# A change to a kernel

A Trainium2 kernel in raw Bass. Each change is traced through the code before it is run; then its result is given, and at the end why.

## The inputs

From the reference program:

~~~python
kernel_name = 'mk_decoder_preln_d4_seqx_r4_181b19'
~~~

The reference program's inputs, by name, type and shape:

~~~text
x: float32 [2, 512, 256]
ctx_1024: float32 [2, 1024, 256]
fside_BxSxS2_0: float32 [2, 512, 1024]
mask_BxS2_if1: int32 [2, 1024]
mask_BxSxS2_ik1: int32 [2, 512, 1024]
L0_attn_ln1_w: float32 [256]
L0_attn_ln1_b: float32 [256]
L0_attn_conv_w: float32 [256, 1, 4]
L0_attn_conv_b: float32 [256]
L0_attn_qk_w: float32 [256, 256]
L0_attn_v_w: float32 [256, 256]
L0_attn_g_w: float32 [256, 256]
L0_attn_g_b: float32 [256]
L0_attn_o_w: float32 [256, 256]
L0_attn_onorm_w: float32 [256]
L0_attn_onorm_b: float32 [256]
L0_attn_gamma_attn: float32 [16, 1, 1]
L0_attn_ln2_w: float32 [256]
L0_attn_ln2_b: float32 [256]
L0_attn_gate_w: float32 [1024, 256]
L0_attn_up_w: float32 [1024, 256]
L0_attn_down_w: float32 [256, 1024]
L0_attn_gamma1: float32 [256]
L0_attn_gamma2: float32 [256]
L0_ffn_A: float32 [6, 100, 16]
L0_ffn_B: float32 [6, 16, 256]
L0_ffn_w_gate: float32 [256, 6]
L0_ffn_wt_w: float32 [256, 256]
L0_ffn_wt_b: float32 [256]
L0_ffn_wd_w: float32 [256, 256]
L0_ffn_wd_b: float32 [256]
L0_ffn_scale: float32 [1]
L1_attn_time_mix_k: float32 [256]
L1_attn_time_mix_v: float32 [256]
L1_attn_time_mix_r: float32 [256]
L1_attn_W_k: float32 [256, 256]
L1_attn_W_v: float32 [256, 256]
L1_attn_W_r: float32 [256, 256]
L1_attn_W_o: float32 [256, 256]
L1_attn_time_decay: float32 [256]
L1_attn_time_first: float32 [256]
L1_xattn_W0: float32 [256, 256]
L1_xattn_W1: float32 [256, 256]
L1_ffn_w1: float32 [1024, 256]
L1_ffn_b1: float32 [1024]
L1_ffn_w2: float32 [256, 1024]
L1_ffn_b2: float32 [256]
L2_attn_w_qkv: float32 [3072, 256]
L2_attn_w_proj: float32 [256, 1024]
L2_attn_b_proj: float32 [256]
L2_xattn_wq_k: float32 [256, 256]
L2_xattn_wq_b: float32 [256]
L2_xattn_wk_k: float32 [256, 256]
L2_xattn_wk_b: float32 [256]
L2_xattn_wv_k: float32 [256, 256]
L2_xattn_wv_b: float32 [256]
L2_xattn_wo_k: float32 [256, 256]
L2_xattn_wo_b: float32 [256]
L2_ffn_Win: float32 [256, 64]
L2_ffn_bin_: float32 [64]
L2_ffn_W1: float32 [64, 16]
L2_ffn_b1: float32 [64, 16]
L2_ffn_W2: float32 [64, 16]
L2_ffn_b2: float32 [64]
L2_ffn_Wout: float32 [64, 256]
L2_ffn_bout: float32 [256]
L3_attn_W_attn: float32 [256, 768]
L3_attn_b_attn: float32 [768]
L3_attn_W_proj: float32 [256, 256]
L3_attn_b_proj: float32 [256]
L3_attn_temperature: float32 [1]
L3_xattn_Wq: float32 [1024, 256]
L3_xattn_bq: float32 [1024]
L3_xattn_Wk: float32 [1024, 256]
L3_xattn_bk: float32 [1024]
L3_xattn_Wv: float32 [1024, 256]
L3_xattn_bv: float32 [1024]
L3_xattn_Wo: float32 [256, 1024]
L3_xattn_bo: float32 [256]
L3_ffn_W1: float32 [1024, 256]
L3_ffn_b1: float32 [1024]
L3_ffn_W2: float32 [256, 1024]
L3_ffn_b2: float32 [256]
~~~

## The kernel

This version passes the check below. Parts that the changes do not touch are left out, as marked.

~~~python
from contextlib import ExitStack, contextmanager
import numpy as np
from concourse import bass, mybir
from concourse.alu_op_type import AluOpType as OP
ACT = mybir.ActivationFunctionType
AX = mybir.AxisListType
F32 = mybir.dt.float32
BF16 = mybir.dt.bfloat16
I32 = mybir.dt.int32
B, S, D, S2 = 2, 512, 256, 1024
NT = B * S
P = 128
DC = D // P
FF = 1024
FC = FF // P
H = 16
E_, L_, R_ = 6, 100, 16
LN_EPS = 1e-5
BIG = 1e30
FMIN = float(np.finfo(np.float32).min)
ROUND = 12582912.0
FX = 4096.0
FXMAX = 8 * FX - 1
HALF = 0.49998
# ... lines 25 to 28 left out
          "L1_attn_time_first", "L1_ffn_b2", "L2_attn_b_proj", "L2_xattn_wo_b", "L2_ffn_bout",
          "L3_attn_b_proj", "L3_xattn_bo", "L3_ffn_b2"]
VEC1024 = ["L1_ffn_b1", "L2_ffn_b1", "L3_ffn_b1"]
VCOL, _n = {}, 0
for _v in VEC256:
    VCOL[_v] = _n
    _n += 2
for _v in VEC1024:
    VCOL[_v] = _n
    _n += 8
for _v in ("L2_ffn_bin_", "L2_ffn_b2", "L0_ffn_scale", "L3_attn_temperature"):
    VCOL[_v] = _n
    _n += 1
NVEC = _n
MHA = {
    "L2_attn": dict(groups=8, heads=2, rows=64, dh=64, keys=S, causal=False, kind="fixed"),
    "L2_xattn": dict(groups=4, heads=4, rows=32, dh=16, keys=S2, causal=False, kind="grouped"),
    "L3_attn": dict(groups=4, heads=4, rows=32, dh=16, keys=S, causal=True, kind="alibi"),
    "L3_xattn": dict(groups=8, heads=2, rows=64, dh=64, keys=S, causal=True, kind="causal"),
}
class Tok:
    def __init__(self, ch, n, loop):
        self.ch, self.n, self.loop = ch, n, loop
class Chan:
    def __init__(self, nc, ctx, name, step=1):
        self.sem, self.step, self.n, self.name = ctx.enter_context(nc.semaphore(name)), step, 0, name
class Loop:
    def __init__(self, i, trips, start):
        self.i, self.trips, self.start, self.open, self.per = i, trips, start, True, None
class Prog:
    def __init__(self, nc, ctx, aps, counts, seen):
        self.nc, self.ctx, self.a = nc, ctx, aps
        self.pe, self.dve, self.act, self.pool, self.sp = nc.tensor, nc.vector, nc.scalar, nc.gpsimd, nc.sync
        self.c = {n: Chan(nc, ctx, "s_" + n) for n in ("pe", "dve", "act", "pool")}
        self.loop, self.waited = None, {}
        self.counts, self.seen = counts, seen
        self.dma_chans = []
    def mark(self, eng, ins):
        ch = self.c[eng]
        ins.then_inc(ch.sem, 1)
        ch.n += 1
        return Tok(ch, ch.n, self.loop)
    def E(self, ins):
        return self.mark("pe", ins)
    def V(self, ins):
        return self.mark("dve", ins)
    def A(self, ins):
        return self.mark("act", ins)
    def G(self, ins):
        return self.mark("pool", ins)
    def dma_chan(self, name):
        ch = Chan(self.nc, self.ctx, "d_" + name, 16)
        self.dma_chans.append(ch)
        return ch
    def dma(self, ch, out, in_, eng=None):
        (eng or self.sp).dma_start(out, in_).then_inc(ch.sem, 16)
        ch.n += 16
        return Tok(ch, ch.n, self.loop)
    def W(self, eng, *toks):
        flat, todo = {}, list(toks)
        while todo:
            t = todo.pop()
            if isinstance(t, (list, tuple)):
                todo += t
            elif t is not None:
                flat.setdefault(t.ch.name, []).append(t)
        for name, ts in flat.items():
            for t in sorted(ts, key=lambda t: -t.n):
                if t.loop is not None and t.loop.open:
                    value, key = t.n + t.loop.i * self.counts[t.loop.name][name], t.n
                elif t.loop is not None:
                    value = t.n + (t.loop.trips - 1) * t.loop.per[name]
                    key = value
                else:
                    value = key = t.n
                k = (id(eng), name)
                if key <= self.waited.get(k, 0):
                    continue
                self.waited[k] = key
                eng.wait_ge(t.ch.sem, value)
    def now(self, *names):
        return [Tok(self.c[n], self.c[n].n, self.loop) for n in names if self.c[n].n]
    def plain(self, eng, name):
        if self.loop is not None:
            eng.wait_ge(self.c[name].sem, 1)
    def meet(self, *dma):
        toks = self.now("pe", "dve", "act", "pool")
        for eng in (self.pe, self.dve, self.act, self.pool, self.sp):
            self.W(eng, toks, *dma)
    @contextmanager
    def fori(self, name, trips):
        self.meet()
        every = list(self.c.values()) + self.dma_chans
        start = {ch.name: ch.n for ch in every}
        self.counts.setdefault(name, {})
        with self.nc.Fori(0, trips) as i:
            loop = Loop(i, trips, start)
            loop.name = name
            for ch in every:
                self.counts[name].setdefault(ch.name, 0)
            self.loop, self.waited = loop, {}
            for eng in (self.pe, self.dve, self.act, self.pool, self.sp):
                for n in ("pe", "dve", "act", "pool"):
                    ch = self.c[n]
                    if self.counts[name][ch.name]:
                        eng.wait_ge(ch.sem, start[ch.name] + i * self.counts[name][ch.name])
            yield i
            per = {ch.name: ch.n - start[ch.name] for ch in every}
        self.seen[name] = {k: v for k, v in per.items() if v}
        loop.per, loop.open = per, False
        for ch in every:
            ch.n = start[ch.name] + trips * per[ch.name]
        self.loop, self.waited = None, {}
        self.meet()
def view(t, off, *dims):
    n = int(np.prod(dims))
    ap = t[:, off:off + n]
    if len(dims) == 1:
        return ap
    names = "abcd"[:len(dims)]
    pat = "p (" + " ".join(names) + ") -> p " + " ".join(names)
    return ap.rearrange(pat, **{k: v for k, v in zip(names[1:], dims[1:])})
def decoder(nc, a, stages, counts, seen):
    ctx = ExitStack()
    with ctx:
        def sb(name, cols, dt=F32):
            return ctx.enter_context(nc.sbuf_tensor(name, [P, cols], dt))
        g = Prog(nc, ctx, a, counts, seen)
        g.X = view(sb("resid", DC * NT), 0, DC, NT)
        g.Hn = view(sb("normed", DC * NT), 0, DC, NT)
        g.ctxK = view(sb("ctx_keys", 16 * D), 0, 16, D)
        g.ctxT = view(sb("ctx_feat", DC * B * S2), 0, DC, B * S2)
        g.WA = sb("arena_a", 8192)
        g.WB = sb("arena_b", 8192)
        g.work = sb("work", 19 * 1024)
        g.wst = sb("head_weights", 3 * DC * P + P + 8)
        g.vec = sb("vecs", NVEC)
        g.one = sb("mean_matrix", P)
        g.iden = sb("identity", P)
        g.small = sb("small", 256)
        g.ps = ctx.enter_context(nc.psum_tensor("ps", [P, 4096], F32))
        g.ring = [None] * 4
        g.ring_i = 0
        g.d_in = g.dma_chan("in")
        g.d_ctx = g.dma_chan("ctx")
        g.d_w = g.dma_chan("w")
        g.d_w2 = g.dma_chan("w2")
        g.d_st = g.dma_chan("stage")
        g.d_out = g.dma_chan("out")
        g.dma(g.d_in, g.vec[:, :], a["vecs"])
        g.dma(g.d_in, g.iden[:, :], a["ident"])
        t_in = g.dma(g.d_in, g.X, a["xT"].rearrange("(c p) t -> p c t", p=P))
        g.dma(g.d_ctx, g.ctxK, a["ctx_keys"].rearrange("(k p) d -> p k d", p=P), nc.scalar)
        g.t_ctx = g.dma(g.d_ctx, g.ctxT, a["ctxT"].rearrange("(c p) t -> p c t", p=P), nc.scalar)
        g.V(nc.vector.memset(g.one[:, :], 1.0 / D))
        const = sb("constants", 3)
        g.eps, g.ln15, g.e9 = (const[:, j:j + 1] for j in range(3))
        for ap, value in ((g.eps, LN_EPS), (g.ln15, 15 * float(np.log(2.0))), (g.e9, 1e-9)):
            g.V(nc.vector.memset(ap, value))
        g.meet(t_in, g.t_ctx)
        g.resid = [t_in, t_in]
        for s in stages:
            STAGES[s](g)
            g.meet()
            g.ring = [None] * 4
        t_out = g.dma(g.d_out, a["out"].rearrange("(c p) t -> p c t", p=P), g.X)
        g.W(nc.sync, t_out)
def vcol(g, name, c=0):
    return g.vec[:, VCOL[name] + c:VCOL[name] + c + 1]
def slot(g):
    i = g.ring_i
    g.ring_i = (i + 1) % 4
    g.W(g.pe, g.ring[i])
    return i, g.ps[:, i * 1024:(i + 1) * 1024]
def half(n):
    return slice(n * S, (n + 1) * S)
def layernorm(g, src, dst, ready, sq, tmp, w=None, b=None, put=None):
# ... lines 206 to 209 left out
    for n in range(B):
        g.W(g.pe, ready[n])
        for c in range(DC):
            mm = g.pe.matmul(mean[:, half(n)], one, src[:, c, half(n)], start=c == 0, stop=c == DC - 1)
        t1.append(g.E(mm))
    t2 = []
    for n in range(B):
        g.W(g.dve, t1[n], ready[n])
        for c in range(DC):
            t = g.V(g.dve.tensor_tensor(dst[:, c, half(n)], src[:, c, half(n)], mean[:, half(n)], OP.subtract))
        t2.append(t)
    g.ring[im] = t2[-1]
    t3 = []
    for n in range(B):
        g.W(g.act, t2[n])
        t3.append(g.A(g.act.activation(sq[:, :, half(n)], dst[:, :, half(n)], ACT.Square)))
    t4 = []
    for n in range(B):
        g.W(g.pe, t3[n])
        for c in range(DC):
            mm = g.pe.matmul(var[:, half(n)], one, sq[:, c, half(n)], start=c == 0, stop=c == DC - 1)
        t4.append(g.E(mm))
    t6 = []
    for n in range(B):
        g.W(g.act, t4[n])
        t5 = g.A(g.act.activation(tmp[:, half(n)], var[:, half(n)], ACT.Ln, bias=g.eps))
        g.W(g.act, t5)
        t6.append(g.A(g.act.activation(tmp[:, half(n)], tmp[:, half(n)], ACT.Exp, scale=-0.5)))
    g.ring[iv] = t6[-1]
    out = []
    for n in range(B):
        g.W(g.dve, t6[n])
        for c in range(DC):
            last = w is None
            o = put(c, n) if last and put is not None else dst[:, c, half(n)]
            t = g.V(g.dve.tensor_tensor(o, dst[:, c, half(n)], tmp[:, half(n)], OP.mult))
            if not last:
                g.W(g.dve, t)
                o = put(c, n) if put is not None else dst[:, c, half(n)]
                t = g.V(g.dve.tensor_scalar(o, dst[:, c, half(n)], vcol(g, w, c), vcol(g, b, c), OP.mult, OP.add))
        out.append(t)
    return tuple(out)
def project(g, wT, src, kts, mts, evac, ready, src_ap=None):
    out = []
    for m in range(mts):
        i, ps = slot(g)
        for n in range(B):
            g.W(g.pe, ready[n] if isinstance(ready, tuple) else ready)
            for k in range(kts):
                rhs = src_ap(k, n) if src_ap else src[:, k, half(n)]
                mm = g.pe.matmul(ps[:, half(n)], wT[:, k, m * P:(m + 1) * P], rhs, start=k == 0, stop=k == kts - 1)
        t = g.E(mm)
        g.ring[i] = evac(m, ps, t)
        out.append(g.ring[i])
    return out
def add_resid(g, bias=None, scale=None):
    toks = []
    def evac(m, ps, t):
        g.W(g.dve, t)
        if bias is None:
            t = g.V(g.dve.tensor_tensor(g.X[:, m, :], ps, g.X[:, m, :], OP.add))
        else:
            t = g.V(g.dve.scalar_tensor_tensor(out=g.X[:, m, :], in0=ps, scalar=vcol(g, bias, m),
                                               in1=g.X[:, m, :], op0=OP.add, op1=OP.add))
        g.resid = [t, t]
        return t
    return evac
def load(g, ch, dst, src, *after):
    g.W(g.sp, *after)
    return g.dma(ch, dst, src)
def l0_attn(g):
    a = g.a
    A, Bt, w = g.WA, g.WB, g.work
    tw = load(g, g.d_w, A[:, :], a["w_l0_attn"])
    W = {n: view(A, i * 512, 2, 256) for i, n in enumerate(("qk", "v", "g", "o"))}
# ... lines 285 to 289 left out
    K = 1024
# ... lines 291 to 298 left out
    t1 = layernorm(g, g.X, hin, g.resid, sq, tmp)
    z = g.G(g.pool.memset(hpad[:, :, :, 0:3], 0.0))
    t2 = layernorm(g, hin, g.Hn, t1, sq, tmp, "L0_attn_ln1_w", "L0_attn_ln1_b",
                   put=lambda c, n: hpad[:, c, n, 3:])
    g.W(g.dve, z)
    tx = []
    for c in range(DC):
# ... lines 306 to 308 left out
        for j in range(1, 4):
            g.W(g.dve, t)
            t = g.V(g.dve.scalar_tensor_tensor(out=xc[:, c], in0=hpad[:, c, :, j:j + S], scalar=vcol(g, f"cw{j}", c),
                                               in1=xc[:, c], op0=OP.mult, op1=OP.add))
        tx.append(t)
    t = g.V(g.dve.memset(ones, 1.0))
    g.W(g.dve, t)
    td = []
    for c in range(DC):
# ... lines 318 to 321 left out
        g.W(g.dve, t)
        td.append(t)
    t = g.V(g.dve.tensor_scalar(rdec, dec, 1e-6, None, OP.add))
    g.W(g.dve, t)
# ... lines 326 to 328 left out
    def ev_qk(m, ps, t):
        g.W(g.act, t)
        g.A(g.act.activation(kk[:, m, :], ps, ACT.Copy))
        return g.A(g.act.activation(sq[:, m, :], ps, ACT.Square))
    tq = project(g, W["qk"], xcf, DC, DC, ev_qk, tx[-1])
    def ev_v(m, ps, t):
        g.W(g.act, t)
        return g.A(g.act.activation(v[:, m, :], ps, ACT.Copy))
    tv = project(g, W["v"], xcf, DC, DC, ev_v, tx[-1])
    for m in range(DC):
        i, ps = slot(g)
        g.W(g.pe, tq[m])
        for n in range(B):
            mm = g.pe.matmul(ps[:, half(n)], blk, sq[:, m, half(n)], start=True, stop=True)
        t = g.E(mm)
        g.W(g.dve, t)
        t = g.V(g.dve.tensor_scalar(tmp, ps, 1e-24, None, OP.max))
        g.ring[i] = t
        g.W(g.act, t)
        t = g.A(g.act.activation(tmp, tmp, ACT.Ln, scale=2.0 ** 30))
# ... lines 349 to 353 left out
    def ev_g(m, ps, t):
        g.W(g.act, t)
        return g.A(g.act.activation(gate[:, m, :], ps, ACT.Sigmoid, bias=vcol(g, "L0_attn_g_b", m)))
# ... lines 357 to 379 left out
    def ev_o(m, ps, t):
        g.W(g.act, t)
        return g.A(g.act.activation(ao[:, m, :], ps, ACT.Copy))
# ... lines 383 to 392 left out
    sil = [view(w, 15 * K, NT), view(w, 16 * K, NT)]
    ts = [None, None]
    th = None
    for m in range(FC):
        def ev_gate(_, ps, t):
            g.W(g.act, t, ts[m % 2])
            g.tsil = g.A(g.act.activation(sil[m % 2], ps, ACT.Silu))
            return g.tsil
        def ev_up(_, ps, t):
            g.W(g.dve, t, g.tsil)
            ts[m % 2] = g.V(g.dve.tensor_tensor(hid[:, m, :], ps, sil[m % 2], OP.mult))
            return ts[m % 2]
        project(g, Wg[:, :, m * P:(m + 1) * P], h2, DC, 1, ev_gate, tn)
        th = project(g, Wu[:, :, m * P:(m + 1) * P], h2, DC, 1, ev_up, tn)[0]
    def ev_d(m, ps, t):
        g.W(g.dve, t)
        t = g.V(g.dve.scalar_tensor_tensor(out=x2[:, m, :], in0=ps, scalar=vcol(g, "L0_attn_gamma2", m),
                                           in1=x2[:, m, :], op0=OP.mult, op1=OP.add))
        g.W(g.dve, t)
        t2 = g.V(g.dve.tensor_tensor(g.X[:, m, :], g.X[:, m, :], x2[:, m, :], OP.add))
        g.resid = [t2, t2]
        return t
# ... lines 415 to 444 left out
        g.ring[i] = t
        g.resid[b] = t
def l0_ffn(g):
# ... lines 448 to 452 left out
    WT, WD = view(Bt, 3500, 2, D), view(Bt, 4100, 2, D)
# ... lines 454 to 487 left out
    PT = view(w, 3 * K, E_, NT)
# ... lines 489 to 524 left out
        g.ring[i] = te
# ... lines 526 to 576 left out
def l1_attn(g):
# ... lines 578 to 580 left out
    W = {n: view(Bt, i * 512, 2, 256) for i, n in enumerate(("k", "v", "r", "o"))}
# ... lines 582 to 600 left out
    flat = {n: x.rearrange("p c b s -> p c (b s)") for n, x in mixed.items()}
    g.W(g.pe, tw)
    def copy_to(dst, func=ACT.Copy):
        def ev(m, ps, t):
            g.W(g.act, t)
            return g.A(g.act.activation(dst[:, m, :], ps, func))
        return ev
# ... lines 608 to 626 left out
    sp, sn = view(A, 4200, 2, B, S), view(g.WB, 4200 - 100, 2, B, S)
# ... lines 628 to 630 left out
    def clamp_exp(dst, t):
        g.W(g.dve, t)
        t = g.V(g.dve.tensor_scalar(dst, dst, -30.0, None, OP.max))
        g.W(g.act, t)
        return g.A(g.act.activation(dst, dst, ACT.Exp))
    te = []
    for c in range(DC):
        p0, p1 = pb[:, c, :, 0:S], pb[:, c, :, 1:]
        t = g.V(g.dve.scalar_tensor_tensor(out=sp[:, c], in0=p0, scalar=vcol(g, "L1_attn_time_decay", c),
                                           in1=p1, op0=OP.add, op1=OP.subtract))
        t1_ = g.V(g.dve.tensor_tensor(sn[:, c], kb[:, c], p1, OP.subtract))
        te.append(clamp_exp(sp[:, c], t))
        te.append(clamp_exp(sn[:, c], t1_))
        t = g.V(g.dve.tensor_scalar(uk[:, c], kb[:, c], vcol(g, "L1_attn_time_first", c), None, OP.add))
        g.W(g.dve, t)
# ... lines 646 to 648 left out
        t1_ = g.V(g.dve.tensor_tensor(sc[:, c], uk[:, c], mx[:, c], OP.subtract))
        te.append(clamp_exp(so[:, c], t))
        te.append(clamp_exp(sc[:, c], t1_))
    g.W(g.dve, te, tv)
    for c in range(DC):
        t = g.V(g.dve.tensor_tensor(sn[:, c], sn[:, c], vb[:, c], OP.mult))
        g.W(g.dve, t)
        for b in range(B):
            tq = g.V(g.dve.tensor_tensor_scan(qb[:, c, b, 1:], sp[:, c, b], sn[:, c, b], 0.0, OP.mult, OP.add))
        t = g.V(g.dve.tensor_tensor(mx[:, c], so[:, c], sc[:, c], OP.add))
        g.W(g.act, t)
# ... lines 660 to 672 left out
def l1_xattn(g):
# ... lines 674 to 676 left out
    W = [view(Bt, 0, 2, D), view(Bt, 512, 2, D)]
# ... lines 678 to 680 left out
    u = view(w, 3 * K, 2, NT)
    tu = list(layernorm(g, g.X, u, g.resid, sq, tmp))
    g.W(g.dve, tmk)
    tmk = g.V(g.dve.tensor_scalar(madd, mraw, 0.0, FMIN, OP.is_equal, OP.mult))
    key = view(w, 5 * K, 2, NT)
    prob = [view(w, (7 + j) * K, S2) for j in range(4)]
    PT = [view(w, 11 * K, 8, S), view(w, 15 * K, 8, S)]
# ... lines 688 to 691 left out
    for hop in range(2):
        def ev(m, ps, t):
            g.W(g.act, t)
            return g.A(g.act.activation(key[:, m, :], ps, ACT.Copy))
        tk = project(g, W[hop], u, DC, DC, ev, tuple(tu))
        g.W(g.pe, tk)
        for b in range(B):
            for qt in range(4):
# ... lines 700 to 702 left out
                for hf in range(2):
                    for c in range(DC):
                        mm = g.pe.matmul(ps[:, half(hf)], key[:, c, q0:q0 + P],
                                         g.ctxT[:, c, b * S2 + hf * S:b * S2 + (hf + 1) * S], start=c == 0, stop=c == 1)
                t = g.E(mm)
                nm, su, rs = (sm[:, o + j:o + j + 1] for o in (0, 8, 16))
                g.W(g.dve, t, pfree[j])
                t = g.ring[i] = g.V(g.dve.tensor_tensor_reduce(prob[j], ps, madd[:, b, :], -1.0, BIG * 3e8, OP.add,
                                                               OP.min, nm))
                g.W(g.act, t)
# ... lines 713 to 722 left out
                g.W(g.act, t, ptfree[b])
                tpt = g.ring[i] = g.A(g.act.activation(PT[b][:, :, qt * P:(qt + 1) * P],
                                                       ps.rearrange("p (k t) -> p k t", k=8), ACT.Copy))
                n_u += 1
# ... lines 727 to 733 left out
            g.W(g.dve, t)
            t = g.ring[i] = g.V(g.dve.tensor_tensor(u[:, :, half(b)], ps.rearrange("p (c s) -> p c s", c=2),
                                                    u[:, :, half(b)], OP.add))
            tu[b] = t
# ... lines 738 to 740 left out
def quantize(g, src, dst, tmp, sc, ready, engine=None):
    am, s, inv, al = (sc[:, i:i + 1] for i in range(4))
    g.W(g.dve, ready)
    t = g.V(g.dve.tensor_reduce(am, src, AX.X, OP.max, apply_absolute_value=True))
    g.W(g.pool, t)
    t = g.G(g.pool.partition_all_reduce(al, am, P, bass.bass_isa.ReduceOp.max))
    g.W(g.dve, t)
    t = g.V(g.dve.tensor_scalar(s, al, 1e-6, 1.0 / 127, OP.max, OP.mult))
# ... lines 749 to 777 left out
    def ev1(m, ps, t):
        g.W(g.act, t, tb1)
        return g.A(g.act.activation(hid[:, m, :], ps, ACT.Gelu, scale=ss[:, 0:1], bias=b1s[:, m:m + 1]))
# ... lines 781 to 791 left out
    def ev2(m, ps, t):
        g.W(g.dve, t)
        t = g.V(g.dve.tensor_scalar(o[:, m, :], ps, ss[:, 1:2], b2s[:, m:m + 1], OP.mult, OP.add))
        g.W(g.dve, t)
        t2 = g.V(g.dve.tensor_tensor(g.X[:, m, :], g.X[:, m, :], o[:, m, :], OP.add))
        g.resid = [t2, t2]
        return t
    project(g, W2q.rearrange("p (c f) -> p c f", c=FC), hidq.rearrange("p (c t) -> p c t", c=FC), FC, DC, ev2,
            [tq, tw2])
def mha(g, name):
    a, w, K = g.a, g.work, 1024
    cf = MHA[name]
    kind, nh, rows, keys = cf["kind"], cf["heads"], cf["rows"], cf["keys"]
    cross = name.endswith("xattn")
    nk = keys // P
    src = g.ctxT if cross else g.Hn
    kstride = S2 if cross else S
    q = [view(w, h * K, NT) for h in range(nh)]
    kT = view(w, 4 * K, B, keys)
    v = view(w, 6 * K, B, nk, P)
    NP = 3
    prob = [view(w, (8 + j) * K, keys) for j in range(NP)]
    PT = [view(w, (11 + 4 * j) * K, nh, nk, P) for j in range(2)]
# ... lines 815 to 817 left out
    sm = view(g.small, 0, 64)
    fixed = kind == "fixed"
    A, Bt = g.WA, g.WB
    fx = [view(A, o, K) for o in (0, K, 2 * K, 3 * K, 6 * K, 7 * K)] if fixed else None
    oT = view(A, 0, 8, NT) if not fixed and kind != "grouped" else None
    if fixed:
        oT = view(Bt, 0, 8, NT)
        sgn = [view(A, 4096 + j * 512, 512) for j in range(2)]
        nint = [view(A, 5120 + j * 512, 512).bitcast(I32) for j in range(2)]
    if kind == "grouped":
        G = view(A, 0, B, 4, S2)
        NEG = view(Bt, 0, B, 4, S2)
# ... lines 830 to 837 left out
        oT = None
    if kind in ("alibi", "causal"):
        rel = view(Bt, 0, S)
        tr = load(g, g.d_w, rel, a["rel" if kind == "alibi" else "causal"])
        g.W(g.dve, tr)
        g.W(g.pool, tr)
        if kind == "alibi":
            slopes = g.wst[:, 768 + P + 2:768 + P + 2 + nh]
            bias = [view(Bt, (1 + h) * S, S) for h in range(nh)]
    zero = []
    g.meet()
    for h in range(nh):
        zero.append(g.G(g.pool.memset(q[h], 0.0)))
    if kind == "grouped":
        oT = None
    scale = {"fixed": 1.0, "grouped": 0.25, "alibi": 0.25, "causal": 0.125}[kind]
    if kind == "alibi":
        rt = view(g.small, 100, 1)
        t = g.V(g.dve.reciprocal(rt, vcol(g, "L3_attn_temperature")))
        g.W(g.dve, t)
        t = g.V(g.dve.tensor_scalar(rt, rt, 0.25, None, OP.mult))
        g.W(g.dve, t)
        scale = rt
    wsrc = a["w_" + name]
    if kind == "grouped":
        oT = g.ctxK.rearrange("p k d -> p (k d)").rearrange("p (g t) -> p g t", t=NT)
    with g.fori(name, cf["groups"]) as gi:
        g.ring = [None] * 4
        g.ring_i = 0
        tw = g.dma(g.d_st, g.wst[:, 0:768], wsrc[gi])
        tw = g.dma(g.d_st, bqk, a["bqk_" + name][gi])
        tw = g.dma(g.d_st, bv, a["bv_" + name][gi].partition_broadcast(P))
        if kind == "alibi":
            tw = g.dma(g.d_st, slopes, a["slopes"][gi].partition_broadcast(P))
        for e in (g.pe, g.dve, g.act, g.pool):
            g.W(e, tw)
        if kind == "alibi":
            for h in range(nh):
                g.plain(g.pool, "pool")
                tb = g.G(g.pool.tensor_scalar(bias[h], rel, slopes[:, h:h + 1], 1.0, OP.mult, OP.mult))
        def fixed_point(src_ps, t, dst, sc_out, parts, st):
            y, s_ = st
            g.W(g.act, t)
            t = g.A(g.act.activation(y, src_ps, ACT.Copy, scale=FX))
            g.W(g.act, t)
            tf = t
            t1 = g.A(g.act.activation(s_, y, ACT.Sign))
            g.W(g.dve, t1)
            t = g.V(g.dve.tensor_scalar(y, y, FXMAX, -FXMAX, OP.min, OP.max))
            g.W(g.dve, t)
            n_ = s_.bitcast(I32)
            t = g.V(g.dve.scalar_tensor_tensor(out=n_, in0=s_, scalar=-HALF, in1=y, op0=OP.mult, op1=OP.add))
            g.W(g.dve, t)
            for d_, p0, p1 in parts:
                t = g.V(g.dve.tensor_scalar(d_, n_[p0:p1] if p1 - p0 < P else n_, sc_out, None, OP.mult))
            return tf, t
        i, ps = slot(g)
        for n in range(B):
            for c in range(DC):
                mm = g.pe.matmul(ps[:, half(n)], ws[0][:, c, :], g.Hn[:, c, half(n)], start=c == 0, stop=c == 1)
        t = g.E(mm)
        if fixed:
            parts = [(q[h][h * rows:(h + 1) * rows, :], h * rows, (h + 1) * rows) for h in range(nh)]
            g.ring[i], tq = fixed_point(ps, t, None, 0.125, parts, (fx[0], fx[1]))
        else:
            g.W(g.dve, t)
            for h in range(nh):
                r0 = h * rows
                tq = g.V(g.dve.tensor_scalar(q[h][r0:r0 + rows, :], ps[r0:r0 + rows, :], bqk[r0:r0 + rows, 0:1],
                                             scale if isinstance(scale, float) else scale[r0:r0 + rows, :],
                                             OP.add, OP.mult))
            g.ring[i] = tq
        kf = kT.rearrange("p b k -> p (b k)")
        for b2 in range(max(1, keys * B // NT)):
            i, ps = slot(g)
            for n in range(2):
                k0 = b2 * NT + n * S if keys == S2 else n * kstride
                for c in range(DC):
                    mm = g.pe.matmul(ps[:, half(n)], ws[1][:, c, :], src[:, c, k0:k0 + S], start=c == 0, stop=c == 1)
            t = g.E(mm)
            if fixed:
                g.ring[i], tk = fixed_point(ps, t, None, 1.0 / FX, [(kf, 0, P)], (fx[2], fx[3]))
            else:
                g.W(g.act, t)
                tk = g.ring[i] = g.A(g.act.activation(kf[:, b2 * NT:b2 * NT + NT], ps, ACT.Identity, bias=bqk[:, 1:2]))
        for b2 in range(B * nk // 8):
            i, ps = slot(g)
# ... lines 925 to 932 left out
            if fixed:
                g.ring[i], tv = fixed_point(ps, t, None, 1.0 / FX, [(vf.rearrange("p k d -> p (k d)"), 0, P)],
                                            (fx[4], fx[5]))
            else:
                g.W(g.dve, t)
                tv = g.ring[i] = g.V(g.dve.tensor_tensor(vf[:, b2 * 8:b2 * 8 + 8, :],
                                                         ps.rearrange("p (k d) -> p k d", k=8),
                                                         bv.unsqueeze(1).broadcast_to([P, 8, P]), OP.add))
        g.W(g.pe, tq, tk, tv)
        if kind == "alibi":
            g.W(g.dve, tb)
        g.W(g.pe, g.ring)
        units = [(b, qt, h) for b in range(B) for qt in range(4) for h in range(nh)]
        s_free, t_free, o_free = [None] * 2, [None] * 2, [None] * 2
# ... lines 947 to 949 left out
        def nkeys(qt):
            return (qt + 1) * P if cf["causal"] else keys
        def front(u):
            b, qt, h = units[u]
            n = nkeys(qt)
            sps = g.ps[:, (u % 2) * 1024:(u % 2) * 1024 + n]
            g.W(g.pe, s_free[u % 2])
            q0 = b * S + qt * P
            for o in range(0, n, S):
                e_ = min(n, o + S)
                mm = g.pe.matmul(sps[:, o:e_], q[h][:, q0:q0 + P], kT[:, b, o:e_], start=True, stop=True)
            t = g.E(mm)
            j = u % NP
            p = prob[j][:, 0:n]
            nm, su = sm[:, j:j + 1], sm[:, 8 + j:9 + j]
            if fixed:
                g.W(g.act, t)
                z = u % 2
                t1 = g.A(g.act.activation(sgn[z][:, 0:n], sps, ACT.Sign))
                g.W(g.dve, t, t1, st.get(("n", z)))
                t = g.V(g.dve.scalar_tensor_tensor(out=nint[z][:, 0:n], in0=sgn[z][:, 0:n], scalar=-HALF, in1=sps,
                                                   op0=OP.mult, op1=OP.add))
                s_free[u % 2] = t
                g.W(g.pool, t, p_free[j])
                g.plain(g.pool, "pool")
                t = g.G(g.pool.tensor_scalar(p, nint[z][:, 0:n], FXMAX, -FXMAX, OP.min, OP.max))
                st["n", z] = t
                g.W(g.act, t)
                st[u] = g.A(g.act.activation(p, p, ACT.Exp, scale=1.0 / FX, accum_out=su))
            else:
                g.W(g.dve, t, p_free[j])
                if kind == "grouped":
                    add = NEG[:, b, qt, :]
                elif kind == "alibi":
                    add = bias[h][:, S - n:S]
                else:
                    add = rel[:, S - n:S]
                g.plain(g.dve, "dve")
                t = s_free[u % 2] = g.V(g.dve.tensor_tensor_reduce(p, sps, add, -1.0, BIG * 3e8, OP.add, OP.min, nm))
                g.W(g.act, t)
                st[u] = g.A(g.act.activation(p, p, ACT.Exp, scale=-1.0, bias=nm, accum_out=su))
        def mid(u):
            b, qt, h = units[u]
            n = nkeys(qt)
            j = u % NP
            p = prob[j][:, 0:n]
            su, rs = sm[:, 8 + j:9 + j], sm[:, 16 + j:17 + j]
            g.W(g.dve, st[u])
            t = g.V(g.dve.reciprocal(rs, su))
            g.W(g.dve, t)
            if fixed:
                t = g.V(g.dve.tensor_scalar(rs, rs, FX, None, OP.mult))
                g.W(g.dve, t)
                st["m", u] = g.V(g.dve.tensor_scalar(p, p, rs, 8388607.5, OP.mult, OP.add))
            elif kind == "grouped":
                st["m", u] = g.V(g.dve.scalar_tensor_tensor(out=p, in0=p, scalar=rs, in1=G[:, b, qt, :], op0=OP.mult,
                                                            op1=OP.mult))
            else:
                g.W(g.pool, t)
                g.plain(g.pool, "pool")
                st["m", u] = g.G(g.pool.tensor_scalar(p, p, rs, 1.0, OP.mult, OP.mult))
        def back(u):
            nonlocal n_t
            b, qt, h = units[u]
            n = nkeys(qt)
            j = u % NP
            p = prob[j][:, 0:n]
            r = (u // nh) % 2
            g.W(g.pe, st["m", u])
            for o in range(0, n, S):
                z = n_t % 2
                n_t += 1
                nt = (min(n, o + S) - o) // P
                tps = g.ps[:, 2048 + z * S:2048 + z * S + nt * P]
                g.W(g.pe, t_free[z])
                for kt in range(nt):
                    mm = g.pe.transpose(tps[:, kt * P:(kt + 1) * P], p[:, o + kt * P:o + (kt + 1) * P], g.iden[:, :])
                t = p_free[j] = g.E(mm)
                dst = PT[r][:, h, o // P:o // P + nt, :].rearrange("p k t -> p (k t)")
                if fixed:
                    g.W(g.dve, t, pt_free[r])
                    t = g.V(g.dve.tensor_scalar(dst, tps, -8388608.0, 0.0, OP.add, OP.max))
                else:
                    g.W(g.act, t, pt_free[r])
                    t = g.A(g.act.activation(dst, tps, ACT.Copy))
                t_free[z] = t
            st["b", u] = t
            if h == nh - 1:
                ops = g.ps[:, 3072 + r * S:3072 + r * S + P]
                g.W(g.pe, [st["b", u - x] for x in range(nh)], o_free[r])
                nt = n // P
                for kt in range(nt):
                    for h2 in range(nh):
                        mm = g.pe.matmul(ops[h2 * rows:(h2 + 1) * rows, :], v[:, b, kt, h2 * rows:(h2 + 1) * rows],
                                         PT[r][:, h2, kt, :], start=kt == 0, stop=kt == nt - 1)
                t = pt_free[r] = g.E(mm)
                g.W(g.act, t)
                q0 = b * S + qt * P
                o_free[r] = g.A(g.act.activation(oT[:, gi, q0:q0 + P], ops, ACT.Copy))
        n_u = len(units)
        for u in range(n_u + 2):
# ... lines 1051 to 1057 left out
def out_project(g, name, oT, wo_at, bias, ready):
    n = MHA[name]["groups"]
    wo = view(wo_at, 0, n, D)
    tw = load(g, g.d_w, wo, g.a["wo_" + name])
    g.W(g.pe, tw)
    project(g, wo, oT, n, DC, add_resid(g, bias), ready)
def norm_for(g):
    w, K = g.work, 1024
    return layernorm(g, g.X, g.Hn, g.resid, view(w, 0, 2, NT), view(w, 2 * K, NT))
def fixed_in_place(g, x, tmp, n_cols, t, pre):
    g.W(g.dve, t)
    t = g.V(g.dve.tensor_scalar(x, x, pre, FXMAX, OP.mult, OP.min))
    g.W(g.dve, t)
    t = g.V(g.dve.tensor_scalar(x, x, -FXMAX, None, OP.max))
    g.W(g.act, t)
    t = g.A(g.act.activation(tmp, x, ACT.Sign))
    g.W(g.dve, t)
    ti = tmp.bitcast(I32)
    t = g.V(g.dve.scalar_tensor_tensor(out=ti, in0=tmp, scalar=-HALF, in1=x, op0=OP.mult, op1=OP.add))
    g.W(g.dve, t)
    return g.V(g.dve.tensor_scalar(x, ti, 1.0 / FX, None, OP.mult))
def l2_attn(g):
# ... lines 1080 to 1082 left out
    for m in range(8):
        t.append(fixed_in_place(g, oT[:, m, :], view(g.work, m * 1024, NT), NT, None, 1.0))
    wo = view(g.WA, 0, 8, D)
    tw = load(g, g.d_w, wo, g.a["wo_L2_attn"])
    g.W(g.pe, tw)
    y, z = view(g.work, 8 * 1024, 2, NT), view(g.work, 10 * 1024, 2, NT)
    def ev(m, ps, t):
        g.W(g.act, t)
        t = t0 = g.A(g.act.activation(y[:, m, :], ps, ACT.Identity, bias=vcol(g, "L2_attn_b_proj", m)))
        t = fixed_in_place(g, y[:, m, :], z[:, m, :], NT, t, FX)
        g.W(g.dve, t)
        t = g.V(g.dve.tensor_tensor(g.X[:, m, :], g.X[:, m, :], y[:, m, :], OP.add))
        g.resid = [t, t]
        return t0
    project(g, wo, oT, 8, DC, ev, t)
def l2_xattn(g):
    norm_for(g)
    oT = mha(g, "L2_xattn")
    out_project(g, "L2_xattn", oT, g.WA, "L2_xattn_wo_b", None)
def l2_ffn(g):
    a, w, K = g.a, g.work, 1024
    M = 64
# ... lines 1105 to 1115 left out
    def thin(wT, rhs, kts, dst, bias, ready):
        i, ps = slot(g)
        for n in range(B):
            g.W(g.pe, ready)
            for k in range(kts):
                mm = g.pe.matmul(ps[0:M, half(n)], wT[:, k, :], rhs[:, k, half(n)], start=k == 0, stop=k == kts - 1)
        t = g.E(mm)
        g.W(g.act, t)
        t = g.ring[i] = g.A(g.act.activation(dst[0:M], ps[0:M], ACT.Identity, bias=vcol(g, bias)[0:M]))
        return t
    t = thin(win, g.Hn, DC, s, "L2_ffn_bin_", t1)
    for m in range(FC):
        i, ps = slot(g)
        g.W(g.pe, t)
        for n in range(B):
            mm = g.pe.matmul(ps[:, half(n)], w1[0:M, m * P:(m + 1) * P], s[0:M, half(n)], start=True, stop=True)
        tp = g.E(mm)
        g.W(g.act, tp)
        th = g.ring[i] = g.A(g.act.activation(hid[:, m, :], ps, ACT.Relu, bias=vcol(g, "L2_ffn_b1", m)))
    t = thin(w2, hid, FC, g2, "L2_ffn_b2", th)
    ev = add_resid(g, "L2_ffn_bout")
    for m in range(DC):
        i, ps = slot(g)
        g.W(g.pe, t)
        for n in range(B):
            mm = g.pe.matmul(ps[:, half(n)], wo[0:M, m * P:(m + 1) * P], g2[0:M, half(n)], start=True, stop=True)
        g.ring[i] = ev(m, ps, g.E(mm))
def l3_attn(g):
    norm_for(g)
    oT = mha(g, "L3_attn")
    out_project(g, "L3_attn", oT, g.WB, "L3_attn_b_proj", None)
def l3_xattn(g):
    norm_for(g)
    oT = mha(g, "L3_xattn")
    out_project(g, "L3_xattn", oT, g.WB, "L3_xattn_bo", None)
def ternary(g, src, dst, tmp, sc, ready):
    n = P * 2048
    am, s, inv, al = (sc[:, i:i + 1] for i in range(4))
    g.W(g.dve, ready)
    t = g.V(g.dve.tensor_reduce(am, src, AX.X, OP.add, apply_absolute_value=True))
    g.W(g.pool, t)
    t = g.G(g.pool.partition_all_reduce(al, am, P, bass.bass_isa.ReduceOp.add))
    g.W(g.dve, t)
    t = g.V(g.dve.tensor_scalar(s, al, 1.0 / n, 1e-8, OP.mult, OP.max))
# ... lines 1160 to 1167 left out
def l3_ffn(g):
    a, w, K = g.a, g.work, 1024
    A = g.WA
# ... lines 1171 to 1177 left out
    def ev1(m, ps, t):
        g.W(g.act, t)
        return g.A(g.act.activation(hid[:, m, :], ps, ACT.Gelu, bias=vcol(g, "L3_ffn_b1", m)))
# ... lines 1181 to 1184 left out
STAGES = [l0_attn, l0_xattn, l0_ffn, l1_attn, l1_xattn, l1_ffn, l2_attn, l2_xattn, l2_ffn, l3_attn, l3_xattn, l3_ffn]
def kxm(w):
    k, m = w.shape
    return np.ascontiguousarray(w.reshape(k // P, P, m).transpose(1, 0, 2))
def head_pack(w, rows, dh):
    k = w.shape[0]
    out = np.zeros((k, H, rows), w.dtype)
    out[:, :, :dh] = w.reshape(k, H, dh)
    return out.reshape(k, H * rows)
def lay_out(i):
# ... lines 1195 to 1198 left out
    o["ctxT"] = np.ascontiguousarray(o["ctx_keys"].T)
    o["ident"] = np.eye(P, dtype=f)
    o["blockdiag"] = np.kron(np.eye(P // 16, dtype=f), np.ones((16, 16), f))
    vec = dict(i)
    for j in range(4):
        vec[f"cw{j}"] = i["L0_attn_conv_w"][:, 0, j]
    vec["gamma"] = np.repeat(i["L0_attn_gamma_attn"].reshape(H), D // H)
    vec["L2_ffn_b1"] = i["L2_ffn_b1"].reshape(FF)
    V = np.zeros((P, NVEC), f)
# ... lines 1208 to 1216 left out
    def packs(*ws):
        return np.concatenate([kxm(np.ascontiguousarray(w)).reshape(P, -1) for w in ws], axis=1)
    o["w_l0_attn"] = packs(*(i["L0_attn_" + n].T for n in ("qk_w", "v_w", "g_w", "o_w", "gate_w", "up_w", "down_w")))
    idx = np.linspace(0.0, 1.0, D // H, dtype=f)
    freqs = (f(10.0) ** idx)[None, :] * np.arange(H, dtype=f)[:, None]
    ang = np.arange(S, dtype=f)[:, None] * freqs.reshape(1, D)
    o["cos"] = np.ascontiguousarray(np.cos(ang.astype(np.float64)).astype(f).T)
    o["l0f_AT"] = np.ascontiguousarray(i["L0_ffn_A"].transpose(2, 0, 1).reshape(R_, E_ * L_))
# ... lines 1225 to 1229 left out
    o["rank"] = np.tile(np.arange(E_, 0, -1, dtype=f), (P, 1))
# ... lines 1231 to 1238 left out
    M = 64
# ... lines 1240 to 1247 left out
    wa, ba = i["L3_attn_W_attn"].reshape(D, 3, D), i["L3_attn_b_attn"].reshape(3, D)
    heads = {
        "L2_attn": ([wqkv[j].T for j in range(3)], [z1024] * 3, i["L2_attn_w_proj"].T),
        "L2_xattn": ([i[f"L2_xattn_w{n}_k"] for n in "qkv"], [i[f"L2_xattn_w{n}_b"] for n in "qkv"], i["L2_xattn_wo_k"]),
        "L3_attn": ([wa[:, j] for j in range(3)], [ba[j] for j in range(3)], i["L3_attn_W_proj"]),
        "L3_xattn": ([i["L3_xattn_W" + n].T for n in "qkv"], [i["L3_xattn_b" + n] for n in "qkv"], i["L3_xattn_Wo"].T),
    }
    for n, (ws, bs, wo) in heads.items():
        G, rows, dh = MHA[n]["groups"], MHA[n]["rows"], MHA[n]["dh"]
        wp = [kxm(head_pack(w, rows, dh)).reshape(P, DC, G, P) for w in ws]
        o["w_" + n] = np.ascontiguousarray(np.stack(wp).transpose(3, 1, 0, 2, 4)).reshape(G, P, 3 * DC * P)
        bp = [head_pack(b[None], rows, dh).reshape(G, P) for b in bs]
        o["bqk_" + n] = np.ascontiguousarray(np.stack(bp[:2], axis=2))
        o["bv_" + n] = np.ascontiguousarray(bp[2])
        o["wo_" + n] = kxm(np.ascontiguousarray(head_pack(np.ascontiguousarray(wo.T), rows, dh).T))
    j = np.arange(S)[None, :] - (S - P) - np.arange(P)[:, None]
    o["rel"] = np.where(j <= 0, j, -1e30).astype(f)
    o["causal"] = np.where(j <= 0, 0, -1e30).astype(f)
    start = 2.0 ** (-2.0 ** (-(np.log2(H) - 3)))
    o["slopes"] = np.array([start * start ** h for h in range(H)], f).reshape(4, 4)
    return o
COUNTS = {}
def build(arrays, stages=tuple(range(12))):
    from concourse import bacc
    def make(counts):
        nc = bacc.Bacc("TRN2", target_bir_lowering=False, num_devices=1)
        a = {n: nc.dram_tensor("in_" + n, x.shape, mybir.dt.from_np(x.dtype), kind="ExternalInput").ap()
             for n, x in arrays.items()}
        a["out"] = nc.dram_tensor("out_x", (D, NT), F32, kind="ExternalOutput").ap()
        seen = {}
        decoder(nc, a, stages, counts, seen)
        return nc, seen
    counts = {k: dict(v) for k, v in COUNTS.items()}
    nc, seen = make(counts)
    for k, v in seen.items():
        want = {x: y for x, y in COUNTS.get(k, {}).items() if y}
        if want != v:
            print("COUNTS", k, v)
            nc, seen = make({k: dict(v) for k, v in seen.items()})
            break
    return nc
def kernel(**inputs):
    from concourse.bass_utils import run_bass_kernel_spmd
    arrays = lay_out({k: np.asarray(v) for k, v in inputs.items()})
    nc = build(arrays)
    r = run_bass_kernel_spmd(nc, [{"in_" + k: v for k, v in arrays.items()}], core_ids=[0])
    return np.ascontiguousarray(r.results[0]["out_x"].T).reshape(B, S, D)
~~~

## The check

Each version is built for the chip and then run in the instruction-level simulator with its race detector on. The run must end, and the outputs must be finite and agree with the reference within bounds. A version can fail by a data race, a semaphore race, a deadlock, NaN or inf, wrong values, a read of memory that it has not written, or a refusal by the build. The simulator fills memory that was never written with NaN and refuses most reads of bytes that still belong to an earlier tile.

## Change 1, to the kernel above

~~~diff
--- before.py
+++ after.py
@@ -47,27 +47,24 @@
     "L3_xattn": dict(groups=8, heads=2, rows=64, dh=64, keys=S, causal=True, kind="causal"),
 }
 class Tok:
-    def __init__(self, ch, n, loop):
-        self.ch, self.n, self.loop = ch, n, loop
+    def __init__(self, ch, n):
+        self.ch, self.n = ch, n
 class Chan:
     def __init__(self, nc, ctx, name, step=1):
         self.sem, self.step, self.n, self.name = ctx.enter_context(nc.semaphore(name)), step, 0, name
-class Loop:
-    def __init__(self, i, trips, start):
-        self.i, self.trips, self.start, self.open, self.per = i, trips, start, True, None
 class Prog:
-    def __init__(self, nc, ctx, aps, counts, seen):
+    def __init__(self, nc, ctx, aps):
         self.nc, self.ctx, self.a = nc, ctx, aps
         self.pe, self.dve, self.act, self.pool, self.sp = nc.tensor, nc.vector, nc.scalar, nc.gpsimd, nc.sync
         self.c = {n: Chan(nc, ctx, "s_" + n) for n in ("pe", "dve", "act", "pool")}
-        self.loop, self.waited = None, {}
-        self.counts, self.seen = counts, seen
-        self.dma_chans = []
+        self.inner = {n: Chan(nc, ctx, "l_" + n) for n in ("pe", "dve", "act", "pool")}
+        self.d_st = Chan(nc, ctx, "l_dma", 16)
+        self.waited = {}
     def mark(self, eng, ins):
         ch = self.c[eng]
         ins.then_inc(ch.sem, 1)
         ch.n += 1
-        return Tok(ch, ch.n, self.loop)
+        return Tok(ch, ch.n)
     def E(self, ins):
         return self.mark("pe", ins)
     def V(self, ins):
@@ -77,69 +74,44 @@
     def G(self, ins):
         return self.mark("pool", ins)
     def dma_chan(self, name):
-        ch = Chan(self.nc, self.ctx, "d_" + name, 16)
-        self.dma_chans.append(ch)
-        return ch
+        return Chan(self.nc, self.ctx, "d_" + name, 16)
     def dma(self, ch, out, in_, eng=None):
         (eng or self.sp).dma_start(out, in_).then_inc(ch.sem, 16)
         ch.n += 16
-        return Tok(ch, ch.n, self.loop)
+        return Tok(ch, ch.n)
     def W(self, eng, *toks):
-        flat, todo = {}, list(toks)
+        todo = list(toks)
+        last = {}
         while todo:
             t = todo.pop()
             if isinstance(t, (list, tuple)):
                 todo += t
-            elif t is not None:
-                flat.setdefault(t.ch.name, []).append(t)
-        for name, ts in flat.items():
-            for t in sorted(ts, key=lambda t: -t.n):
-                if t.loop is not None and t.loop.open:
-                    value, key = t.n + t.loop.i * self.counts[t.loop.name][name], t.n
-                elif t.loop is not None:
-                    value = t.n + (t.loop.trips - 1) * t.loop.per[name]
-                    key = value
-                else:
-                    value = key = t.n
-                k = (id(eng), name)
-                if key <= self.waited.get(k, 0):
-                    continue
-                self.waited[k] = key
-                eng.wait_ge(t.ch.sem, value)
+            elif t is not None and t.n > last.get(t.ch.name, (0,))[0]:
+                last[t.ch.name] = t.n, t.ch
+        for name, (n, ch) in last.items():
+            if n > self.waited.get((id(eng), name), 0):
+                self.waited[id(eng), name] = n
+                eng.wait_ge(ch.sem, n)
     def now(self, *names):
-        return [Tok(self.c[n], self.c[n].n, self.loop) for n in names if self.c[n].n]
-    def plain(self, eng, name):
-        if self.loop is not None:
-            eng.wait_ge(self.c[name].sem, 1)
+        return [Tok(self.c[n], self.c[n].n) for n in names if self.c[n].n]
     def meet(self, *dma):
         toks = self.now("pe", "dve", "act", "pool")
         for eng in (self.pe, self.dve, self.act, self.pool, self.sp):
             self.W(eng, toks, *dma)
     @contextmanager
-    def fori(self, name, trips):
+    def fori(self, trips):
         self.meet()
-        every = list(self.c.values()) + self.dma_chans
-        start = {ch.name: ch.n for ch in every}
-        self.counts.setdefault(name, {})
+        outer, outer_waited, self.c = self.c, self.waited, self.inner
         with self.nc.Fori(0, trips) as i:
-            loop = Loop(i, trips, start)
-            loop.name = name
+            self.waited = {}
+            every = list(self.inner.values()) + [self.d_st]
             for ch in every:
-                self.counts[name].setdefault(ch.name, 0)
-            self.loop, self.waited = loop, {}
-            for eng in (self.pe, self.dve, self.act, self.pool, self.sp):
-                for n in ("pe", "dve", "act", "pool"):
-                    ch = self.c[n]
-                    if self.counts[name][ch.name]:
-                        eng.wait_ge(ch.sem, start[ch.name] + i * self.counts[name][ch.name])
+                ch.n = 0
             yield i
-            per = {ch.name: ch.n - start[ch.name] for ch in every}
-        self.seen[name] = {k: v for k, v in per.items() if v}
-        loop.per, loop.open = per, False
-        for ch in every:
-            ch.n = start[ch.name] + trips * per[ch.name]
-        self.loop, self.waited = None, {}
-        self.meet()
+            self.meet()
+            self.nc.all_engine_barrier(sems_to_clear=range(every[0].sem.num, every[-1].sem.num + 1))
+        self.c, self.waited = outer, outer_waited
+        self.ring = [None] * 4
 def view(t, off, *dims):
     n = int(np.prod(dims))
     ap = t[:, off:off + n]
@@ -148,12 +120,12 @@
     names = "abcd"[:len(dims)]
     pat = "p (" + " ".join(names) + ") -> p " + " ".join(names)
     return ap.rearrange(pat, **{k: v for k, v in zip(names[1:], dims[1:])})
-def decoder(nc, a, stages, counts, seen):
+def decoder(nc, a, stages):
     ctx = ExitStack()
     with ctx:
         def sb(name, cols, dt=F32):
             return ctx.enter_context(nc.sbuf_tensor(name, [P, cols], dt))
-        g = Prog(nc, ctx, a, counts, seen)
+        g = Prog(nc, ctx, a)
         g.X = view(sb("resid", DC * NT), 0, DC, NT)
         g.Hn = view(sb("normed", DC * NT), 0, DC, NT)
         g.ctxK = view(sb("ctx_keys", 16 * D), 0, 16, D)
@@ -173,7 +145,6 @@
         g.d_ctx = g.dma_chan("ctx")
         g.d_w = g.dma_chan("w")
         g.d_w2 = g.dma_chan("w2")
-        g.d_st = g.dma_chan("stage")
         g.d_out = g.dma_chan("out")
         g.dma(g.d_in, g.vec[:, :], a["vecs"])
         g.dma(g.d_in, g.iden[:, :], a["ident"])
@@ -861,7 +832,7 @@
     wsrc = a["w_" + name]
     if kind == "grouped":
         oT = g.ctxK.rearrange("p k d -> p (k d)").rearrange("p (g t) -> p g t", t=NT)
-    with g.fori(name, cf["groups"]) as gi:
+    with g.fori(cf["groups"]) as gi:
         g.ring = [None] * 4
         g.ring_i = 0
         tw = g.dma(g.d_st, g.wst[:, 0:768], wsrc[gi])
@@ -873,7 +844,6 @@
             g.W(e, tw)
         if kind == "alibi":
             for h in range(nh):
-                g.plain(g.pool, "pool")
                 tb = g.G(g.pool.tensor_scalar(bias[h], rel, slopes[:, h:h + 1], 1.0, OP.mult, OP.mult))
         def fixed_point(src_ps, t, dst, sc_out, parts, st):
             y, s_ = st
@@ -971,7 +941,6 @@
                                                    op0=OP.mult, op1=OP.add))
                 s_free[u % 2] = t
                 g.W(g.pool, t, p_free[j])
-                g.plain(g.pool, "pool")
                 t = g.G(g.pool.tensor_scalar(p, nint[z][:, 0:n], FXMAX, -FXMAX, OP.min, OP.max))
                 st["n", z] = t
                 g.W(g.act, t)
@@ -984,7 +953,6 @@
                     add = bias[h][:, S - n:S]
                 else:
                     add = rel[:, S - n:S]
-                g.plain(g.dve, "dve")
                 t = s_free[u % 2] = g.V(g.dve.tensor_tensor_reduce(p, sps, add, -1.0, BIG * 3e8, OP.add, OP.min, nm))
                 g.W(g.act, t)
                 st[u] = g.A(g.act.activation(p, p, ACT.Exp, scale=-1.0, bias=nm, accum_out=su))
@@ -1006,7 +974,6 @@
                                                             op1=OP.mult))
             else:
                 g.W(g.pool, t)
-                g.plain(g.pool, "pool")
                 st["m", u] = g.G(g.pool.tensor_scalar(p, p, rs, 1.0, OP.mult, OP.mult))
         def back(u):
             nonlocal n_t
@@ -1266,25 +1233,13 @@
     start = 2.0 ** (-2.0 ** (-(np.log2(H) - 3)))
     o["slopes"] = np.array([start * start ** h for h in range(H)], f).reshape(4, 4)
     return o
-COUNTS = {}
 def build(arrays, stages=tuple(range(12))):
     from concourse import bacc
-    def make(counts):
-        nc = bacc.Bacc("TRN2", target_bir_lowering=False, num_devices=1)
-        a = {n: nc.dram_tensor("in_" + n, x.shape, mybir.dt.from_np(x.dtype), kind="ExternalInput").ap()
-             for n, x in arrays.items()}
-        a["out"] = nc.dram_tensor("out_x", (D, NT), F32, kind="ExternalOutput").ap()
-        seen = {}
-        decoder(nc, a, stages, counts, seen)
-        return nc, seen
-    counts = {k: dict(v) for k, v in COUNTS.items()}
-    nc, seen = make(counts)
-    for k, v in seen.items():
-        want = {x: y for x, y in COUNTS.get(k, {}).items() if y}
-        if want != v:
-            print("COUNTS", k, v)
-            nc, seen = make({k: dict(v) for k, v in seen.items()})
-            break
+    nc = bacc.Bacc("TRN2", target_bir_lowering=False, num_devices=1)
+    a = {n: nc.dram_tensor("in_" + n, x.shape, mybir.dt.from_np(x.dtype), kind="ExternalInput").ap()
+         for n, x in arrays.items()}
+    a["out"] = nc.dram_tensor("out_x", (D, NT), F32, kind="ExternalOutput").ap()
+    decoder(nc, a, stages)
     return nc
 def kernel(**inputs):
     from concourse.bass_utils import run_bass_kernel_spmd
~~~

### Trace

1. The diff, hunk by hunk.
 - `Tok` loses its `loop` field, and class `Loop` is removed.
 - `Prog.__init__` gains `self.inner` (semaphores `l_pe`, `l_dve`, `l_act`, `l_pool`) and `self.d_st` (`l_dma`). It drops `counts`, `seen` and `dma_chans`.
 - `mark`, `dma` and `now` build two-field tokens. `W` keeps the largest `n` per channel and emits immediate waits only. `plain` is gone.
 - `fori` swaps `self.c` to `inner`, zeroes the Python counts, and ends the body with `meet` plus `all_engine_barrier(sems_to_clear=...)`. It then restores the outer state and resets `self.ring`.
 - `decoder` drops its two arguments and the `stage` channel.
 - `mha` calls `g.fori(cf["groups"])`, and four `g.plain` calls are removed.
 - `build` makes one pass, and `COUNTS` is removed. No buffer, PSUM address, shape or operand changes.

2. `W` compared with the old one. Tokens are flattened. `t.n > last.get(t.ch.name, (0,))[0]` keeps the largest, and one `wait_ge` is emitted unless `self.waited` already covers it. The old code sorted in descending order and skipped lower keys, so outside a loop it emitted the same wait for tokens that were made outside loops. `last[...] = n, ch` is a tuple whose `[0]` is `n`, and the default `(0,)` also indexes. The skip is sound because a semaphore only rises between clears. No difference remains outside loops for tokens that were made outside loops.

3. Names. Every printed use of `g.d_st` is inside the loop of `mha`, and the attribute now comes from `Prog`. No printed line still uses `g.plain`, `g.dma_chans`, `counts` or `Tok(..., loop)`. `build` calls `decoder(nc, a, stages)` and `decoder` calls `Prog(nc, ctx, a)`, so the arities match. Left-out lines in l0_attn, l0_ffn and others could name `d_st`; they are not guessed at.

4. Loop entry, using `L2_attn`. Before `fori`, `q[h]` is zeroed on Pool by `zero.append(g.G(...))`. Then `self.meet()` runs while `self.c` is still the outer dictionary, so all five engines wait for the last `s_pool`, `s_dve`, `s_act` and `s_pe` counts. That covers the memsets, `norm_for`'s writes of `g.Hn`, and `rt` for alibi. The DMA for `rel` was waited on by DVE and Pool before, and the causal user of `rel` is DVE. Only after this does `self.c` become `inner`.

5. First trip. Inner semaphores are at 0 and the counts are 0. `tw` is 16, then 32, then 48 on `l_dma` (64 for alibi). PE, DVE, ACT and Pool each wait for the last value. Could the shared semaphore let 48 be met early? With three DMAs of 16 each, 48 needs every increment, and the Trainium skill's DMA page says the full increment means the data has landed. The four-DMA alibi case waits for 64 by the same sum. No intermediate value is waited on.

6. Waits inside the body. For unit 0 of a causal head, PE marks the score matmul, DVE waits on it and on `p_free[0]` (None), and ACT waits on DVE. `mid` then waits on ACT, and `back` waits on `st["m", u]`. These tokens all belong to `l_*` channels created in the same traced body. At unit 3, `j` returns to 0 and `p_free[0]` is the transpose of unit 0. Every value is now a constant, equal to the old value less its start and its trip offset, so the waits cover the same producers. `st` and `pt_free` lines 947 to 949 are left out, yet the neighbouring `s_free`, `t_free`, `o_free` and the ring are visibly re-created in the body.

7. The four removed `plain` waits. Each was `eng.wait_ge(sem, 1)` on the engine's own channel inside a loop. What did they protect? At the alibi site, Pool's `bias[h]` writes read `rel` and `slopes`, both landed by `g.W(g.pool, tw)`. Distinct `h` write distinct columns. In `front`, fixed: `g.W(g.pool, t, p_free[j])` names the `nint` producer and the prob reader. In `front`, else: `g.W(g.dve, t, p_free[j])` names the matmul and the transpose; `nm` of slot `j` was last read by ACT's Exp three units back, and that Exp precedes the scaling and transpose behind `p_free[j]`. In `mid`, `g.W(g.pool, t)` orders `rs`. A threshold of 1 orders nothing beyond the first instruction, so no data edge leaves with them.

8. End of a trip. `self.meet()` uses inner channels: each of the five engines waits for the final `l_pe`, `l_dve`, `l_act` and `l_pool` counts, the last `oT` copy on ACT included. SP never waits on `l_dma` itself. Could the clear of `l_dma` run before its increments? PE, DVE, ACT and Pool pass 48 before their first compute mark, and the clear sits behind a barrier on all engines. All increments have landed. `wst`, `bqk` and `bv` are rewritten by SP in the next trip only after that barrier, and their readers are finished.

9. Which semaphores are cleared: `range(every[0].sem.num, every[-1].sem.num + 1)`. `every` is pe, dve, act, pool, `d_st`. Creation order in `__init__` is the four `inner` channels followed directly by `d_st`, with no other semaphore between. With ascending numbering the range is exactly those five. With any other numbering the range would be wrong; the printed code does not show the allocator, so this is a residual risk. The outer `s_*` are created earlier and the `d_*` later, so neither falls inside.

10. Middle and last trips. In trip 4 of 8 the semaphores restart at 0 and the same immediate waits apply. Could a fast engine increment or wait before the clear lands? That depends on whether `all_engine_barrier` holds engines until its clear is done. The argument bundles clearing with the barrier, and the Trainium skill does not say how. In the last trip the clear also runs, since it is in the body. The second `mha` call (`L2_xattn`) therefore finds the semaphores at 0, matching `ch.n = 0`.

11. After the loop. `self.c` and `self.waited` return to the outer values. Outer semaphores never moved during the loop, so the outer `n` is exact, and the old multiplication by trips is not needed. The removed trailing `meet` is replaced by the last barrier. Do inner tokens leak out? `g.ring` is reset, `out_project` gets `ready` None, and `l2_attn` passes `None` to `fixed_in_place`. `g.resid` still holds an outer token from before, since the loop never writes `g.X`. A leaked token would have read a cleared semaphore and hung; none is printed.

12. Deadlock check. PE's final `meet` wait needs the other engines' last marks, and none of those lies after their own `meet`. All five engines reach one barrier per trip, and every engine runs the same trip count. No cycle forms.

13. Weighing. Outer counting stays consistent, inner counting restarts with its semaphores, and every dropped wait is covered. The riskiest new access is SP's `wst` load of the next trip, with its increment on the just-cleared `l_dma`; it is closed by `self.meet()` followed by `all_engine_barrier(sems_to_clear=...)`. What remains uncertain is the barrier's internals and the semaphore numbering. The forecast is a pass.

Verdict before the run: it passes the check (chance of passing: 87 in 100).

### Result

The version passed the check.

## Why change 1 passed

A near version deadlocked:

~~~text
DeadlockException: Deadlock detected!
simulate(): machine quiescent with 47 timeline(s) still parked — deadlock:
  core 0 I-3021: parked on SemWait { wait: SyncWait { sync_type: semaphore, id: 106, ant_name: Some("l_act"), wait_mode: sem_ge_imm, wait_value: Some(1), wait_reg: None }, receive_overhead_ns: 29 }
  core 0 I-3038: parked on SemWait { wait: SyncWait { sync_type: semaphore, id: 100, ant_name: Some("s_pe"), wait_mode: sem_ge_imm, wait_value: Some(166), wait_reg: None }, receive_overhead_ns: 8 }
[cut]
~~~

From that version to this one:

~~~diff
--- before.py
+++ after.py
@@ -112,4 +112,5 @@
             self.nc.all_engine_barrier(sems_to_clear=range(every[0].sem.num, every[-1].sem.num + 1))
         self.c, self.waited = outer, outer_waited
+        self.ring = [None] * 4
 def view(t, off, *dims):
     n = int(np.prod(dims))
~~~

The easiest place to break is the seam after `fori`. The body fills `g.ring` with tokens of the `l_*` channels, and `all_engine_barrier(sems_to_clear=...)` sets those semaphores back to 0 at the end of each trip. The next `slot(g)` runs `g.W(g.pe, g.ring[i])`, so a token left in the ring would make PE wait for a count that nothing raises until the next loop. `self.ring = [None] * 4` drops the tokens. The last `meet` and barrier already finished the work they named.

The near version lacks only that line, and its message shows a wait on `l_act` for 1. The likely site is `l2_attn`. In its body the fixed kind uses slots 0, 1 and 2, and `g.ring[0]` holds `tf`, the first ACT mark. The output `project` takes slot 3 (None), then slot 0, and waits for `l_act` at 1. The wait on `s_pe` for 166 fits an engine waiting for a PE mark behind it.

In the starting kernel a leaked token was harmless: semaphores were never cleared, and a closed loop's token gave `t.n + (t.loop.trips - 1) * t.loop.per[name]`, a count already reached. The deciding rule comes from the code, confirmed by the message: a token dies with its semaphore's clear.

The trace in hindsight. The forecast was right. Step 11 decided it: "`g.ring` is reset", and a leaked token "would have read a cleared semaphore and hung", which is what the near version did. One detail of step 7 is false: `g.W(g.pool, tw)` covers the load of `slopes` but not that of `rel`, which is loaded on `g.d_w` before the loop and is covered by `g.W(g.pool, tr)`, as step 4 says. Its conclusion stands. Step 9 left the numbering open; ids 100 for `s_pe` and 106 for `l_act` fit ascending creation order, and the pass supports it. Step 10 rested on how the barrier orders its clear; the passing run found no fault there in the simulator, while the chip is not run. Steps 3 and 6 named left-out lines; the run met no failure from them. Step 11 could have added which slot would carry the stale token.

To carry over. When a loop gets its own semaphores that are cleared each trip, list every variable that outlives the loop and may hold a token from inside, such as a slot ring, and find the line that empties it before the next wait.
